# A change to a kernel

A Trainium2 kernel in raw Bass. Each change is traced through the code before it is run; then its result is given, and at the end why.

## The inputs

From the reference program:

~~~python
kernel_name = 'mk_early_fusion_d2_tok_img512_r4_1bf166'
~~~

The reference program's inputs, by name, type and shape:

~~~text
x: float32 [32, 3, 96, 96]
txt: float32 [32, 77, 128]
L0_tok_W_main: float32 [64, 768]
L0_tok_b_main: float32 [64]
L0_tok_W_sx: float32 [16, 768]
L0_tok_b_sx: float32 [16]
L0_tok_W_sy: float32 [16, 768]
L0_tok_b_sy: float32 [16]
L0_tok_ln_g: float32 [128]
L0_tok_ln_b: float32 [128]
L0_attn_qkv1_w: float32 [128, 384]
L0_attn_qkv2_w: float32 [128, 384]
L0_attn_proj_w: float32 [128, 128]
L0_attn_conv1_w: float32 [16, 6]
L0_attn_conv1_b: float32 [16]
L0_attn_conv2_w: float32 [4, 16]
L0_attn_conv2_b: float32 [4]
L0_attn_chain_logit: float32 []
L0_ffn_Wg: float32 [128, 8]
L0_ffn_W1: float32 [8, 128, 256]
L0_ffn_b1: float32 [8, 256]
L0_ffn_W2: float32 [8, 256, 128]
L0_ffn_b2: float32 [8, 128]
L1_attn_Wq: float32 [128, 128]
L1_attn_bq: float32 [128]
L1_attn_Wk: float32 [128, 128]
L1_attn_bk: float32 [128]
L1_attn_Wv: float32 [128, 128]
L1_attn_bv: float32 [128]
L1_attn_Wo: float32 [128, 128]
L1_attn_bo: float32 [128]
L1_attn_rel_k: float32 [137, 16]
L1_attn_rel_v: float32 [137, 16]
L1_ffn_router_w: float32 [128, 8]
L1_ffn_router_b: float32 [8]
L1_ffn_Wi: float32 [8, 128, 512]
L1_ffn_Wh: float32 [8, 128, 512]
L1_ffn_b: float32 [8, 512]
L1_ffn_Wo: float32 [8, 128, 128]
L1_ffn_bo: float32 [8, 128]
~~~

## The kernel

This version passes the check below. Parts that the changes do not touch are left out, as marked.

~~~python
from contextlib import ExitStack, contextmanager
import numpy as np
import concourse.bass as bass
from concourse import mybir
F32 = mybir.dt.float32
F16 = mybir.dt.float16
ALU = mybir.AluOpType
ACT = mybir.ActivationFunctionType
AX_X = mybir.AxisListType.X
B = 32
NT = 36
TX = 77
N = NT + TX
D = 128
H = 8
# ... lines 16 to 44 left out
def over_banks(ps, bank, banks, parts, width):
    return ps[0:parts, bank:bank + banks, 0:HB * width].rearrange("p k (h n) -> p k h n", h=HB)
# ... lines 47 to 49 left out
def after(engine, sem, count):
    if count > 0:
        engine.wait_ge(sem, count)
def ln_tiles(ph, tag, parts):
    return {n: ph.sb(f"{tag}_{n}", [parts, B, 6] if n == "stats" else [parts, B])
            for n in ("stats", "sum", "diff", "var", "std", "rstd", "offset")}
def ln_variance(dve, steps, t, images, var_ready):
    st = t["stats"][:, images]
    dve.tensor_tensor(t["sum"][:, images], st[:, :, 1], st[:, :, 4], ALU.add).then_inc(steps.sem, 1)
    dve.tensor_tensor(t["diff"][:, images], st[:, :, 1], st[:, :, 4], ALU.subtract).then_inc(steps.sem, 1)
    steps.n += 2
    steps.done(dve.tensor_tensor(t["var"][:, images], st[:, :, 2], st[:, :, 5], ALU.add))
    steps.done(dve.scalar_tensor_tensor(t["diff"][:, images], t["diff"][:, images], D / 4.0, t["diff"][:, images], ALU.mult, ALU.mult))
    dve.tensor_tensor(t["var"][:, images], t["diff"][:, images], t["var"][:, images], ALU.add).then_inc(var_ready, 1)
# ... lines 64 to 69 left out
def norm_and_turn(nc, name, h, hT, ps, ident, eps, hn=None, gate=None, gate_in=None, gate_count=0):
    M, G, BY_ACT = 8, B // 8, 6
    BY_DVE = M - BY_ACT
    with Phase(nc, name) as ph:
# ... lines 74 to 80 left out
        with ph.block() as block:
# ... lines 82 to 129 left out
            def _(act):
# ... lines 131 to 135 left out
                for g in range(G):
# ... lines 137 to 142 left out
                    for k in range(2 * g, 2 * g + 2):
                        act.wait_ge(s["turned"], k + 1)
                        act.activation(hT[:, 4 * k:4 * k + 4, :], ps[:, k, 0:4 * N].rearrange("p (b n) -> p b n", n=N),
                                       ACT.Copy).then_inc(s["moved"], 1)
                act.wait_ge(s["moved"], B // 4)
def front(nc, h, hT, ps, ident, eps, dram, next_loads, w_chain, next_in):
    CW, M, G, PARTS = 14, 8, B // 8, 4
    COLS = M * NT
    with Phase(nc, "front") as ph:
# ... lines 152 to 165 left out
        with ph.block() as block:
# ... lines 167 to 228 left out
            def _(act):
# ... lines 230 to 251 left out
                def move_rows(g):
                    for half in range(2):
                        act.wait_ge(s["row_turned"], 2 * g + half + 1)
                        b = M * g + 4 * half
                        act.activation(hT[:, b:b + 4, :], ps[:, 6 + half, 0:4 * N].rearrange("p (b n) -> p b n", n=N),
                                       ACT.Copy).then_inc(s["hT_ready"], 1)
# ... lines 258 to 289 left out
                    x = tok[:, g % 2]
                    dve.tensor_tensor(x, x, gain[:].unsqueeze(1).broadcast_to([NT, M, D]), ALU.mult).then_inc(s["gained"], 1)
                def shifts(g):
                    dve.wait_ge(s["gained"], g + 1)
                    dve.tensor_tensor(h[0:NT, images(g), :], tok[:, g % 2], shift[:].unsqueeze(1).broadcast_to([NT, M, D]),
                                      ALU.add).then_inc(s["h_ready"], 1)
                dve.wait_ge(s["small_in"], 48)
                for g in range(G + 1):
                    if g < G:
                        tok_stats(g)
                        ln_variance(dve, tok_steps, tok_ln, images(g), s["tok_var"])
                    if g:
                        dve.wait_ge(s["h_ready"], g)
                        dve.wait_ge(txt_in[g - 1], 16)
                        row_stats(g - 1, range(0, 3))
                    if g < G:
                        dve.wait_ge(s["tok_std"], g + 1)
                        ln_scale(dve, tok_steps, tok_ln, images(g), s["tok_scale"])
                    if g:
                        row_stats(g - 1, range(3, M))
                        dve.wait_ge(s["row_stats"], M * g)
                        ln_variance(dve, row_steps, row_ln, images(g - 1), s["row_var"])
                    if g < G:
                        gains(g)
                    if g:
                        dve.wait_ge(s["row_std"], g)
                        ln_scale(dve, row_steps, row_ln, images(g - 1), s["row_scale"])
                    if g < G:
                        shifts(g)
def logic_attention(nc, h, hT, ps, ident, eps, dram, room):
    W = H * N
    R, G, C = 16, 7, 6
    RING, SAVED = 8, 5
    UNITS, STEPS, PAIRS = 15, 8, 4
# ... lines 324 to 330 stand in the diff
        w_m, w_n = sb("w_m", [D, 2, 128]), sb("w_n", [D, 2, 128])
        w_v, w_out = sb("w_v", [D, 2 * D]), sb("w_out", [D, D])
        which, half_mask = sb("which", [128, 2]), sb("half_mask", [128, 2])
        key_hot, w1_rows = sb("key_hot", [128, 4]), sb("w1_rows", [128, 16])
        g_hot, w2_rows = sb("g_hot", [128, 8]), sb("w2_rows", [128, 4])
        b1, b2, w_chain = sb("b1", [128, 1]), sb("b2", [128, 1]), sb("w_chain", [N, 1])
        one, tiny = sb("one", [128, 1]), sb("tiny", [128, 1])
        w1, w2 = sb("w1", [128, 4, 16]), sb("w2", [128, 4, 4, 2])
        w_gate = sb("w_gate", [D, 8])
        loads = [(w_m, "la_w_m"), (w_n, "la_w_n"), (w_v, "la_w_v"), (w_out, "la_w_out"), (which, "la_which"),
                 (half_mask, "ra_half_mask"), (key_hot, "la_key_hot"), (w1_rows, "la_w1_rows"), (g_hot, "la_g_hot"),
                 (w2_rows, "la_w2_rows"), (b1, "la_b1"), (b2, "la_b2"), (w_gate, "ec_w_gate")]
        ALL_IN = 16 * (len(loads) + 1)
        consts_in = ph.sem("consts_in")
        front(nc, h, hT, ps, ident, eps, dram, loads, w_chain, consts_in)
        q, k = sb("q", [128, 2, 2 * N]), sb("k", [128, 2 * N])
        V1 = sb("V1", [N, 5, D])
        P, PT = room[:].rearrange("p (b i h n) -> p b i h n", b=2, i=2, h=H), sb("PT", [N, 2, W])
        rows, ln = room[:, 0:B * D].rearrange("p (b d) -> p b d", b=B), ln_tiles(ph, "ln", N)
        S, ST = sb("S", [N, 4, 2, W]), sb("ST", [N, 2, W])
        Cr, Cl = sb("Cr", [N, 3, W]), sb("Cl", [N, W])
        pairs, left = sb("pairs", [128, RING, W]), sb("left", [32, 2, W])
        hid, opened = sb("hid", [128, 4, 2, HALF]), sb("opened", [128, 2, 2, HALF])
        gate = sb("gate", [N, 4, W])
        diff, soft = sb("diff", [N, W]), sb("soft", [N, W])
        mix, ET = sb("mix", [N, 2, W]), sb("ET", [N, W])
        T, ych, yT = sb("T", [N, D]), sb("ych", [128, 4, N]), sb("yT", [128, N])
        top, total, inv = sb("top", [N, 2, H]), sb("total", [N, 2 * H]), sb("inv", [N, 2 * H])
        mix_top, mix_total, mix_inv = sb("mix_top", [N, H]), sb("mix_total", [N, H]), sb("mix_inv", [N, H])
        names = ("zeroed act_setup dve_setup qk_made qk_ready S_made half_made S_out ST_out top_ready shifted "
                 "conv_made hid_ready gate_made opened_ready PT_made PT1_out PT2_out V_made V_ready prod_made tail_made ln_ready tail_logged "
                 "T_ready chain_made ych_step ych_ready ET_made ET_ready base_made y_step yT_ready out_made added "
                 "P_raised sum_step inv_ready P_ready mix_step gates_used two_terms mix_top_step mixed E_raised E_step "
                 "E_inv E_ready diff_ready abs_ready abs_raised soft_logged soft_ready "
# ... lines 365 to 372 left out
        def ok(b):
            return 0 <= b < B
        def col(i):
            return slice(i * N, (i + 1) * N)
        def two(x):
            return x.rearrange("p (k c) -> p k c", k=2)
        def banks(bank, parts=N):
            return ps[0:parts, bank:bank + 2, 0:HALF]
# ... lines 381 to 390 left out
        with ph.block() as block:
            @block.sync
            def _(sp):
# ... lines 394 to 420 left out
                for p in range(-3, B):
# ... lines 422 to 424 left out
                        sp.wait_ge(ln_saved[n % 2], 64 * (n // 2 + 1))
                        maps_in(n, 0)
                        last_row_in(n)
                        for g in range(1, 4):
                            maps_in(n, g)
                    if ok(p):
                        gates_out(p, 0)
                    if ok(n):
                        maps_in(n, 4)
                        maps_in(n, 5)
                    if ok(p):
                        gates_out(p, 1)
                    if ok(z):
                        sp.wait_ge(s["ST_out"], 2 * z + 2)
                        save(z, 2, ST[:], S_saved)
                    if ok(n):
                        maps_in(n, 6)
                    if ok(p):
                        gates_out(p, 2)
                    if ok(z):
                        sp.wait_ge(s["S_out"], 2 * z + 2)
                        save(z, 0, S[:, z % 4], S_saved)
                    if ok(p):
                        gates_out(p, 3)
                    if ok(f):
                        sp.wait_ge(s["ln_ready"], 2 * f + 1)
                        save(f, 4, Cr[:, f % 3:f % 3 + 1], ln_saved)
                        sp.wait_ge(s["ln_ready"], 2 * f + 2)
                        sp.wait_ge(s["tail_logged"], f + 1)
                        save(f, 5, Cl[:].unsqueeze(1), ln_saved)
            @block.gpsimd
            def _(pool):
                pool.memset(left[:], 0.0).then_inc(s["zeroed"], 1)
                for p in PERIODS:
# ... lines 459 to 473 stand in the diff
                            if i == 0:
                                after(pool, s["tail_made"], z - 1)
                            pool.tensor_tensor(P[:, z % 2, i, :, 0:N], by_head(S[:, z % 4, i]), per_head(top[:, i]),
                                               ALU.subtract).then_inc(s["shifted"], 1)
                    if ok(m):
                        pool.wait_ge(s["E_inv"], m + 1)
                        x = by_head(mix[:, m % 2])
                        pool.tensor_tensor(x, x, per_head(mix_inv[:]), ALU.mult).then_inc(s["E_ready"], 1)
            @block.tensor
            def _(pe):
                def conv(c, g):
                    slot = (G * c + g) % RING
                    if g == G:
                        pe.wait_ge(left_in[c % 2], 16 * (c // 2 + 1))
                    else:
                        pe.wait_ge(ring[slot], 16 * ((G * c + g) // RING + 1))
                    for i in range(4 if g < G else 1):
                        u = 2 * g + i // 2
                        if i == 0 and g == 0:
                            after(pe, s["hid_ready"], UNITS * c)
                            pe.wait_ge(s["ln_ready"], 2 * min(c + 2, B))
                        elif i % 2 == 0 and g:
                            pe.wait_ge(s["hid_ready"], UNITS * c + u - 1)
                        rows = slice(32 * i, 32 * i + 32)
                        for hf in range(2):
                            x = slice(hf * HALF, (hf + 1) * HALF)
                            mm = pe.matmul(ps[64 * hf:64 * hf + 64, CA + i, 0:HALF], w1[rows].rearrange("p r o -> p (r o)"),
                                           left[:, c % 2, x] if g == G else pairs[rows, slot, x], start=True, stop=True)
                        if i % 2 or g == G:
                            mm.then_inc(s["conv_made"], 1)
                def gates(c, g):
                    if g % 2 == 0:
                        after(pe, s["opened_ready"], PAIRS * c + g // 2)
# ... lines 507 to 514 left out
                def score(z, i, part):
                    if part == 0:
                        if i == 0:
                            pe.wait_ge(s["qk_ready"], z + 1)
                            after(pe, s["ych_ready"], z - 1)
                            after(pe, s["added"], z - 5)
                        elif i < 3:
                            pe.wait_ge(s["ST_out"], 2 * z + i)
                        else:
                            pe.wait_ge(s["S_out"], 2 * z + 1)
                    else:
                        pe.wait_ge(s["half_made"], 4 * z + i + 1)
                    for t in range(2):
                        for bank in range(2):
                            j = 2 * part + bank
                            rows = slice(32 * j, 32 * j + 32)
                            sides = k[rows, col(t)], q[rows, i % 2, col(t)]
                            mm = pe.matmul(ps[0:N, X + bank, col(2 * t + part)], *(sides if i < 2 else sides[::-1]),
                                           start=True, stop=True)
                    mm.then_inc(s["S_made"] if part else s["half_made"], 1)
                def turn_softmax(f, i):
                    pe.wait_ge(s["P_ready"], 2 * f + i + 1)
                    after(pe, s["ln_ready"], 2 * f)
                    for hd in range(H):
                        tr = pe.transpose(ps[0:N, (CB, CA)[i] + hd // HB, col(hd % HB)], P[:, f % 2, i, hd, 0:N], ident[0:N, 0:N])
                    tr.then_inc(s["PT_made"], 1)
# ... lines 541 to 543 left out
                def right_product(f):
                    pe.wait_ge(s["PT1_out"], f + 1)
                    for hd in range(H):
                        mm = pe.matmul(ps[0:N, CB + hd // HB, col(hd % HB)], PT[:, 0, col(hd)], P[:, f % 2, 1, hd, 0:N],
                                       start=True, stop=True)
                    mm.then_inc(s["prod_made"], 1)
                def left_product(f):
                    pe.wait_ge(s["PT2_out"], f + 1)
                    pe.wait_ge(s["V_ready"], f + 1)
                    for hd in range(H):
                        bank, at = (CA + hd // 3, hd % 3) if hd < FIRST else (X, hd - FIRST)
                        mm = pe.matmul(ps[0:N, bank, at * PV:(at + 1) * PV], PT[:, 1, col(hd)], P[:, f % 2, 0, hd, :],
# ... lines 556 to 572 left out
                def chain(b):
                    pe.wait_ge(s["tail_logged"], b + 1)
                    attend(X, T[:], PT[:, 0]).then_inc(s["chain_made"], 1)
# ... lines 576 to 582 left out
                    after(pe, s["opened_ready"], PAIRS * min(b - 3, B))
                    for side, w in enumerate((w_n, w_m)):
                        for t in range(2):
                            mm = pe.matmul(ps[:, GA, col(2 * side + t)], w[:, t, :], hT[:, b, :], start=True, stop=True)
                    mm.then_inc(s["qk_made"], 1)
                def output(e):
                    pe.wait_ge(s["yT_ready"], e + 1)
                    pe.matmul(ps[0:N, Y, 256:256 + D], yT[:], w_out[:], start=True, stop=True).then_inc(s["out_made"], 1)
                def turn_rows(k):
                    pe.wait_ge(s["rows_ready"], k + 1)
                    if k == 0:
                        pe.wait_ge(s["hid_ready"], UNITS * B)
                    elif k == 4:
                        pe.wait_ge(s["ET_ready"], B)
                    elif k == 6:
                        pe.wait_ge(s["ych_ready"], B)
                    elif k == 7:
                        pe.wait_ge(s["added"], B)
                    for i in range(4):
                        tr = pe.transpose(ps[:, k, i * N:(i + 1) * N], rows[:, 4 * k + i, :], ident[0:N, 0:N])
                    tr.then_inc(s["rows_turned"], 1)
                def gate_rows(k):
                    pe.wait_ge(s["rows_moved"], k + 1)
                    for i in range(4):
                        mm = pe.matmul(ps[0:N, k, 4 * N + 8 * i:4 * N + 8 * i + 8], hT[:, 4 * k + i, :], w_gate[:], start=True, stop=True)
                    mm.then_inc(s["gated"], 1)
                pe.wait_ge(consts_in, ALL_IN)
                pe.wait_ge(s["dve_setup"], 6)
                for p in PERIODS:
                    e, f = p - 2, p + 2
                    for g in range(STEPS):
                        if g == 0 and ok(p + 1):
                            chain(p + 1)
                        if ok(p):
# ... lines 617 to 625 stand in the diff
                        turn_softmax(f, 0)
                        turn_softmax(f, 1)
                        values(f)
                        right_product(f)
                    if ok(e):
                        turn_mix(e)
                    if p == B:
                        for four in range(4):
                            turn_rows(four)
                            if four >= 2:
                                gate_rows(four - 2)
                    if ok(f):
                        left_product(f)
                    if ok(e):
                        base(e)
                    if ok(p + 4):
                        project(p + 4)
                    if ok(e):
                        output(e)
                for four in range(4, 8):
                    turn_rows(four)
                    gate_rows(four - 2)
                gate_rows(6)
                gate_rows(7)
                pe.wait_ge(s["gated"], 8)
            @block.scalar
            def _(act):
                def units(c, u):
                    act.wait_ge(s["conv_made"], UNITS * c + u + 1)
                    if u >= 4:
                        act.wait_ge(s["gate_made"], STEPS * c + (u - 4) // 2 + 1)
                    else:
                        after(act, s["gate_made"], STEPS * c - (1 if u < 2 else 0))
                    bank, n = (CA, CB)[u % 2], 2 if u < 2 * G else 1
                    act.activation(hid[:, u % 4, 0:n], ps[:, bank:bank + n, 0:HALF], ACT.Gelu_apprx_tanh, bias=b1[:])\
                       .then_inc(s["hid_ready"], 1)
                def open_gates(c, pair):
                    act.wait_ge(s["gate_made"], STEPS * c + 2 * pair + 2)
                    after(act, gates_in[pair % 2], 64 * ((PAIRS * c + pair) // 2))
                    act.activation(opened[:, pair % 2], ps[:, GA:GA + 2, 0:HALF], ACT.Tanh, bias=b2[:], scale=0.5)\
                       .then_inc(s["opened_ready"], 1)
                def turned_scores(z, i):
                    act.wait_ge(s["S_made"], 4 * z + i + 1)
# ... lines 669 to 678 stand in the diff
                def raise_scores(z):
                    act.wait_ge(s["shifted"], 2 * z + 2)
                    x = P[:, z % 2].rearrange("p i h n -> p (i h) n")[:, :, 0:N]
                    act.activation(x, x, ACT.Exp).then_inc(s["P_raised"], 1)
                def raise_difference(c):
                    act.wait_ge(s["abs_ready"], c + 1)
                    act.activation(soft[:], soft[:], ACT.Exp, scale=-1.0).then_inc(s["abs_raised"], 1)
                def softplus(c):
                    act.wait_ge(s["abs_raised"], c + 1)
                    act.activation(soft[:], soft[:], ACT.Ln, bias=one[0:N]).then_inc(s["soft_logged"], 1)
                def log_right(f):
                    act.wait_ge(s["prod_made"], 2 * f + 1)
                    act.activation(two(Cr[:, f % 3]), banks(CB), ACT.Ln, bias=tiny[0:N]).then_inc(s["ln_ready"], 1)
                def log_left(f):
                    act.wait_ge(s["T_ready"], 2 * f + 1)
                    if f >= 1:
                        act.wait_ge(ln_saved[(f - 1) % 2], 64 * ((f - 1) // 2 + 1))
                    x = ps[0:N, CA:CA + 2, 0:3 * PV].rearrange("p k (h n) -> p k h n", n=PV)
                    act.activation(Cl[:, 0:FIRST * N].rearrange("p (k h n) -> p k h n", k=2, n=N), x[:, :, :, 0:N],
                                   ACT.Ln, bias=tiny[0:N]).then_inc(s["ln_ready"], 1)
                    act.wait_ge(s["T_ready"], 2 * f + 2)
                    x = ps[0:N, X, 0:2 * PV].rearrange("p (h n) -> p h n", n=PV)
                    act.activation(Cl[:, FIRST * N:W].rearrange("p (h n) -> p h n", n=N), x[:, :, 0:N],
                                   ACT.Ln, bias=tiny[0:N]).then_inc(s["tail_logged"], 1)
                def root(n, images):
                    act.wait_ge(s["row_var"], n + 1)
                    act.activation(ln["std"][:, images], ln["var"][:, images], ACT.Sqrt, bias=eps[0:N], scale=1.0 / D)\
                       .then_inc(s["row_std"], 1)
                def scale_rows(k):
                    act.wait_ge(s["row_scale"], 1 if 4 * k < EARLY else 2)
                    if k == 0:
                        act.wait_ge(s["tail_made"], B)
                    for b in range(4 * k, 4 * k + 4):
                        a = act.activation(rows[:, b, :], h[:, b, :], ACT.Identity, bias=ln["offset"][:, b:b + 1],
                                           scale=ln["rstd"][:, b:b + 1])
                    a.then_inc(s["rows_ready"], 1)
                def move_rows(k):
                    act.wait_ge(s["rows_turned"], k + 1)
                    act.activation(hT[:, 4 * k:4 * k + 4, :], ps[:, k, 0:4 * N].rearrange("p (b n) -> p b n", n=N),
                                   ACT.Copy).then_inc(s["rows_moved"], 1)
                act.wait_ge(consts_in, ALL_IN)
                signal(act, act.activation(w_chain[:], w_chain[:], ACT.Tanh, scale=0.5), s["act_setup"], 1)
                act.wait_ge(s["dve_setup"], 6)
                for p in PERIODS:
                    m, f, z = p - 1, p + 2, p + 3
                    for u in range(UNITS):
                        if ok(p):
                            units(p, u)
                            if u in (5, 9, 13):
                                open_gates(p, (u - 5) // 4)
                        if ok(z) and u in (1, 5):
# ... lines 730 to 737 stand in the diff
                            if k < 3:
                                scale_rows(k + 1)
                            move_rows(k)
                    if p <= B:
                        act.preload_act_table_set("natural_log_exp_and_others")
                    if ok(m):
                        raise_mix(m)
                    if ok(z):
                        raise_scores(z)
                    if ok(p):
                        raise_difference(p)
                    if ok(f):
                        log_right(f)
                    if ok(f):
                        log_left(f)
                    if ok(p):
                        softplus(p)
                    if p < B - 1:
                        act.preload_act_table_set("gelu_apprx_tanh_and_others")
                    if p == B - 1:
                        root(0, slice(0, EARLY))
                for k in range(4, 7):
                    scale_rows(k)
                for k in range(4, 7):
                    move_rows(k)
                root(1, slice(EARLY, B))
                scale_rows(7)
                move_rows(7)
                act.wait_ge(s["rows_moved"], 8)
            @block.vector
            def _(dve):
                def sums(f):
                    dve.wait_ge(s["P_raised"], f + 1)
# ... lines 771 to 774 left out
                def chained(b):
                    dve.wait_ge(s["chain_made"], b + 1)
# ... lines 777 to 779 left out
                def softplus(m):
                    dve.wait_ge(s["soft_logged"], m + 1)
                    dve.wait_ge(s["diff_ready"], m + 1)
                    dve.scalar_tensor_tensor(soft[:], diff[:], 0.0, soft[:], ALU.max, ALU.add).then_inc(s["soft_ready"], 1)
                def straight_scores(z, i):
                    dve.wait_ge(s["S_made"], 4 * z + i + 3)
                    x = S[:, z % 4, i]
                    if i == 0:
                        after(dve, s["mix_step"], 5 * (z - 3))
                    signal(dve, dve.tensor_copy(as_scored(x), scored()), s["S_out"], 2 * z + i + 1)
                    if i == 0:
                        after(dve, s["shifted"], 2 * z)
                    dve.tensor_reduce(top[:, i], by_head(x), AX_X, ALU.max).then_inc(s["top_ready"], 1)
                def mixing(m, i):
                    A = mix[:, m % 2]
                    S1, S2, chain = S[:, m % 4, 0], S[:, m % 4, 1], Cr[:, m % 3]
                    if i == 1:
                        for j in range(2):
                            dve.wait_ge(gates_in[j], 128 * (m + 1))
                        after(dve, s["ET_made"], m - 1)
                        done = dve.scalar_tensor_tensor(A, gate[:, 2], -0.5, gate[:, 0], ALU.mult, ALU.add)
                    elif i == 2:
                        dve.wait_ge(s["soft_ready"], m + 1)
                        done = dve.scalar_tensor_tensor(soft[:], gate[:, 1], 1.0, soft[:], ALU.add, ALU.mult)
                    elif i == 3:
                        done = dve.scalar_tensor_tensor(chain, gate[:, 3], 1.0, chain, ALU.add, ALU.mult)
                    elif i == 4:
                        dve.wait_ge(s["mix_step"], 5 * m + 3)
                        done = dve.scalar_tensor_tensor(A, A, 0.5, S2, ALU.add, ALU.mult)
                    elif i == 5:
                        dve.wait_ge(s["mix_step"], 5 * m + 4)
                        done = dve.scalar_tensor_tensor(A, S1, 2.0, A, ALU.mult, ALU.add)
                    done.then_inc(s["mix_step"], 1)
                    if i == 3:
                        dve.wait_ge(s["mix_step"], 5 * m + 3)
# ... lines 815 to 820 stand in the diff
                    dve.tensor_reduce(mix_top[:], by_head(A), AX_X, ALU.max).then_inc(s["mix_top_step"], 1)
                def mix_shift(m):
                    A = by_head(mix[:, m % 2])
# ... lines 824 to 829 stand in the diff
                    dve.wait_ge(s["PT_made"], 2 * f + 2)
                    after(dve, s["chain_made"], f)
                    dve.tensor_copy(two(PT[:, 1]), banks(CA)).then_inc(s["PT2_out"], 1)
                def values(f):
                    dve.wait_ge(s["V_made"], f + 1)
                    dve.tensor_copy(V1[:, f % 5], ps[0:N, X, 0:D])
                    after(dve, s["tail_made"], f - 1)
                    dve.tensor_copy(P[:, f % 2, 0, :, N:PV], ps[0:N, X, D:2 * D].rearrange("p (h d) -> p h d", d=DK)).then_inc(s["V_ready"], 1)
                def mix_total_of(m):
                    dve.wait_ge(s["E_raised"], m + 1)
                    signal(dve, dve.tensor_reduce(mix_total[:], by_head(mix[:, m % 2]), AX_X, ALU.add), s["E_step"], m + 1)
                    after(dve, s["E_ready"], m)
                    dve.reciprocal(mix_inv[:], mix_total[:]).then_inc(s["E_inv"], 1)
                def turned_mix(e):
                    dve.wait_ge(s["ET_made"], e + 1)
                    after(dve, s["base_made"], e)
                    dve.tensor_copy(two(ET[:]), banks(GA)).then_inc(s["ET_ready"], 1)
                def transported(f):
                    dve.wait_ge(s["prod_made"], 2 * f + 2)
                    after(dve, s["chain_made"], f)
                    dve.tensor_scalar(T[:, 0:FIRST * DK].rearrange("p (k h d) -> p k h d", k=2, d=DK),
                                      ps[0:N, CA:CA + 2, 0:3 * PV].rearrange("p k (h n) -> p k h n", n=PV)[:, :, :, N:PV],
                                      w_chain[:], None, ALU.mult).then_inc(s["T_ready"], 1)
                    dve.wait_ge(s["tail_made"], f + 1)
                    dve.tensor_scalar(T[:, FIRST * DK:D].rearrange("p (h d) -> p h d", d=DK),
                                      ps[0:N, X, 0:2 * PV].rearrange("p (h n) -> p h n", n=PV)[:, :, N:PV],
                                      w_chain[:], None, ALU.mult).then_inc(s["T_ready"], 1)
                def attended(e):
                    dve.wait_ge(s["base_made"], e + 1)
                    after(dve, s["out_made"], e)
                    dve.wait_ge(s["ych_ready"], e + 1)
                    signal(dve, dve.scalar_tensor_tensor(yT[:], ps[:, Y, col(0)], half_mask[:, 0:1], ych[:, e % 4], ALU.mult, ALU.add),
                           s["y_step"], e + 1)
                    dve.scalar_tensor_tensor(yT[:], ps[:, Y, col(1)], half_mask[:, 1:2], yT[:], ALU.mult, ALU.add).then_inc(s["yT_ready"], 1)
                def projected(b):
                    dve.wait_ge(s["qk_made"], b + 1)
                    after(dve, s["S_made"], 4 * b)
                    for i in range(2):
                        dve.tensor_scalar(q[:, i], ps[:, GA, 0:2 * N], which[:, i:i + 1], None, ALU.mult)
                    dve.tensor_copy(k[:], ps[:, GA, 2 * N:4 * N]).then_inc(s["qk_ready"], 1)
                def add_output(e):
                    dve.wait_ge(s["out_made"], e + 1)
                    dve.tensor_tensor(h[:, e, :], ps[0:N, Y, 256:256 + D], h[:, e, :], ALU.add).then_inc(s["added"], 1)
                steps = Steps(dve, s["ln_step"])
                def row_statistics(lo, hi):
                    dve.wait_ge(s["added"], hi)
                    for b in range(lo, hi):
                        dve.bn_stats(ln["stats"][:, b, :], h[:, b, :]).then_inc(s["row_stats"], 1)
                def row_variance(images):
                    dve.wait_ge(s["row_stats"], images.stop)
                    ln_variance(dve, steps, ln, images, s["row_var"])
                def row_scale(n, images):
                    dve.wait_ge(s["row_std"], n + 1)
                    ln_scale(dve, steps, ln, images, s["row_scale"])
                def setup(i, instruction):
                    signal(dve, instruction, s["dve_setup"], i)
                setup(1, dve.memset(one[:], 1.0))
                setup(2, dve.memset(tiny[:], 1e-6))
                dve.wait_ge(consts_in, ALL_IN)
                setup(3, dve.tensor_tensor(w1[:], key_hot[:].unsqueeze(2).broadcast_to([128, 4, 16]),
                                           w1_rows[:].unsqueeze(1).broadcast_to([128, 4, 16]), ALU.mult))
                setup(4, dve.tensor_tensor(w2[:], g_hot[:].rearrange("p (r k) -> p r k", k=2).unsqueeze(2).broadcast_to([128, 4, 4, 2]),
                                           w2_rows[:].unsqueeze(1).unsqueeze(3).broadcast_to([128, 4, 4, 2]), ALU.mult))
                setup(5, dve.tensor_scalar(b2[:], b2[:], 0.5, None, ALU.mult))
                dve.wait_ge(s["act_setup"], 1)
                setup(6, dve.tensor_scalar(w_chain[:], w_chain[:], 0.5, 0.5, ALU.mult, ALU.add))
                for p in PERIODS:
                    m, c, e, f, z = p - 1, p, p - 2, p + 2, p + 3
                    if ok(p + 1):
                        chained(p + 1)
                    if ok(f):
                        sums(f)
                    if p == B:
                        row_scale(0, slice(0, EARLY))
                    if ok(m):
# ... lines 905 to 919 stand in the diff
                    if p == B + 1:
                        row_statistics(EARLY, B - 1)
                    if ok(f):
                        turned_softmax(f)
                        values(f)
                    if ok(m):
                        mix_total_of(m)
                    if ok(e):
                        turned_mix(e)
                    if ok(f):
                        transported(f)
                    if ok(e):
                        attended(e)
                    if ok(p + 4):
                        projected(p + 4)
                    if ok(e):
                        add_output(e)
                row_statistics(B - 1, B)
                row_variance(slice(EARLY, B))
                row_scale(1, slice(EARLY, B))
def expert_choice(nc, h, hT, ps, ident, dram, room):
    E, F, TOP, PLACES = 8, 256, 2 * N // 8, 32
    HALF, Q = B // 2, 4
    GROUPS = HALF // Q
    with Phase(nc, "ec") as ph:
        sb = ph.sb
        hn = room[:, 0:B * D].rearrange("p (b d) -> p b d", b=B)
        w1, b1 = sb("w1", [D, E, F]), sb("b1", [128, E, 2])
        w2, b2 = sb("w2", [128, E, 2, D]), sb("b2", [128, E, D])
        place_no = sb("place_no", [N, PLACES])
        consts_in = ph.sem("consts_in")
        with ph.block() as block:
            @block.sync
            def _(sp):
# ... lines 954 to 975 left out
        with ph.block() as block:
# ... lines 977 to 1047 left out
            def _(act):
                def take_chosen(q):
                    act.wait_ge(s["gathered"], q + 1)
                    act.activation(chosen_x[:, q // GROUPS, :, images(q % GROUPS), :].rearrange("p e i s -> p i e s"),
                                   ps[:, 0:2, :].rearrange("p k (i e s) -> p (k i) e s", e=E, s=PLACES), ACT.Copy)\
# ... lines 1053 to 1069 left out
            def _(dve):
# ... lines 1071 to 1090 left out
                def add(q):
                    bank = 4 if q in (5, 7) else 0
                    dve.wait_ge(s["put_back"], q + 1)
                    part = h[:, images(q), :]
                    dve.tensor_tensor(part, ps[0:N, bank:bank + Q, 0:D], part, ALU.add).then_inc(s["added"], 1)
# ... lines 1096 to 1099 left out
                dve.tensor_tensor(gate[:].rearrange("p (k i) e -> p k i e", i=4), scores,
                                  by_bank.unsqueeze(3).broadcast_to([N, B // 4, 4, E]), ALU.subtract).then_inc(s["shifted"], 1)
# ... lines 1102 to 1144 left out
def relative_attention(nc, h, hT, ps, ident, eps, dram):
    J = 2 * N - 1
    W = H * N
# ... lines 1148 to 1154 left out
    with Phase(nc, "ra") as ph:
# ... lines 1156 to 1193 left out
        def slot(part, t):
            return slice((2 * part + t) * N, (2 * part + t + 1) * N)
        def by_head(x):
            return x.rearrange("p (h n) -> p h n", h=H)
        with ph.block() as block:
            @block.sync
            def _(sp):
                sp.wait_ge(s["scores_made"], B)
                for part in (slice(0, N - 1), slice(N - 1, N)):
                    sp.dma_start(rel_v[part], dram["ra_rel_v"][part]).then_inc(s["tables_in"], 16)
# ... lines 1204 to 1214 left out
            def _(pe):
# ... lines 1216 to 1235 left out
                def distances(b):
                    if b >= SETS:
                        pe.wait_ge(s["raised"], b - SETS + 1)
                    for bank in range(2):
                        for part in range(2):
                            for t in range(2):
                                pe.matmul(ps[0:N, 2 * (b % SETS) + bank, slot(part, t)], weights[:, 4 * part + 2 * bank + t, b, :],
                                          ident[0:N, 0:N], start=(part == 0 and t == 0), stop=False, skip_group_check=True)
                def scores(b, part):
                    if part:
                        pe.wait_ge(s["half_made"], b + 1)
                    for t in range(2):
                        for bank in range(2):
                            j = 2 * part + bank
                            rows4 = slice(32 * j, 32 * j + 32)
                            mm = pe.matmul(ps[0:N, 2 * (b % SETS) + bank, slot(part, t)], q[rows4, t, b, :], kT[rows4, b, :],
                                           start=False, stop=True, skip_group_check=True)
                    mm.then_inc(s["scores_made"] if part else s["half_made"], 1)
                def turn(b):
# ... lines 1255 to 1257 left out
                    for hd in range(H):
                        part, bank, t = hd // 4, hd // 2 % 2, hd % 2
                        place_of = 4 * bank + 2 * part + t
# ... lines 1261 to 1351 left out
            def _(act):
# ... lines 1353 to 1360 left out
                for u in range(CHUNKS):
                    act.wait_ge(s["far_made"], u + 1)
                    act.activation(*far_out(u, 0), ACT.Copy).then_inc(s["far_act"], 1)
# ... lines 1364 to 1376 left out
                for v in range(0, 15, 2):
                    if v == 8:
                        act.wait_ge(s["pick_made"], 1)
                        for r in range(2):
                            a = act.activation(*placed(0, r), ACT.Copy)
                        a.then_inc(s["pick_act"], 1)
                    act.wait_ge(s["y2_made"], v + 1)
                    act.activation(*far_values_out(v), ACT.Copy).then_inc(s["y2_act"], 1)
                act.wait_ge(s["pick_made"], 2)
                for r in range(2):
                    a = act.activation(*placed(1, r), ACT.Copy)
                a.then_inc(s["pick_act"], 1)
            @block.vector
            def _(dve):
# ... lines 1391 to 1414 left out
                def add(c):
                    dve.wait_ge(s["out_made"], c + 1)
                    part = h[:, Q4 * c:Q4 * c + Q4, :]
                    dve.tensor_tensor(part, ps[0:N, 3 * (c % 2) + 2, :].rearrange("p (b d) -> p b d", d=D), part,
# ... lines 1419 to 1455 left out
def lstm_experts(nc, h, hT, ps, ident, eps, dram, out):
# ... lines 1457 to 1466 left out
    with Phase(nc, "ls") as ph:
# ... lines 1468 to 1512 left out
        with ph.block() as block:
            @block.sync
            def _(sp):
# ... lines 1516 to 1541 left out
                def result(t):
                    sp.wait_ge(s["y_added"], t + 1)
                    for part in halves:
                        sp.dma_start(out[t, part], h[part, t, :]).then_inc(s["rows_out"], 16)
# ... lines 1546 to 1629 left out
            def _(act):
                def masks_out(g):
                    act.wait_ge(s["m_turned"], g + 1)
                    ks, n = (slice(1, 4), 3) if g else (slice(0, 1), 1)
                    act.activation(turned_m[:, ks, 0:N], ps[:, 6, 0:n * N].rearrange("p (k n) -> p k n", k=n), ACT.Copy)\
                       .then_inc(s["m_ready"], 1)
                def weights_out(g):
                    act.wait_ge(s["w_turned"], g + 1)
                    ks, n, at = (slice(1, 4), 3, 0) if g else (slice(0, 1), 1, 256)
                    act.activation(turned_w[:, ks, :], ps[:, 6, at:at + n * N].rearrange("p (k n) -> p k n", k=n), ACT.Copy)\
# ... lines 1640 to 1643 left out
                def hT_high(c):
                    lo, hi = PARTS_OF[c]
                    act.activation(by_part[:, 0, lo:hi, 0:N], hT[:, lo:hi, :], ACT.Copy).then_inc(s["hT_high"], 1)
# ... lines 1647 to 1656 left out
                def high_part(q):
                    act.wait_ge(s["state_ready"], q + 1)
                    act.activation(state_parts[:, 0, q % P * 2:q % P * 2 + 2].rearrange("p e c -> p (e c)"), state[:],
                                   ACT.Copy).then_inc(s["high_ready"], 1)
                hT_high(0)
                act.wait_ge(w_in_loaded, 16)
                for p in range(P):
                    act.activation(w_in_parts[:, 0, pair_of(p)], w_in[:, pair_of(p)], ACT.Copy).then_inc(s["w_in_high"], 1)
# ... lines 1665 to 1670 left out
                for q in range(P * T):
# ... lines 1672 to 1688 left out
                    if t == 0:
                        if p == 0:
                            act.wait_ge(w_rec_loaded, 16)
                        act.activation(w_rec_parts[:, 0, pair_of(p)], w_rec[:, pair_of(p)], ACT.Copy).then_inc(s["w_rec_high"], 1)
# ... lines 1693 to 1703 left out
            def _(dve):
# ... lines 1705 to 1735 left out
                def low_part(q):
# ... lines 1737 to 1739 left out
                    dve.tensor_tensor(pair[1], state[:], pair[0], ALU.subtract).then_inc(s["low_ready"], 1)
# ... lines 1741 to 1773 left out
                def chosen(g, k):
                    at = steps_of(g)
                    picked = dve.tensor_tensor(mask[:, at, :, k], pick[:, at], wide(late[:, at], at), ALU.is_equal)
                    if k == 1:
                        signal(dve, picked, s["masks_ready"], g + 1)
                        dve.tensor_tensor(gap[:, at], best[:, 1, at], best[:, 0, at], ALU.subtract).then_inc(s["gap_ready"], 1)
# ... lines 1780 to 1790 left out
                def hT_low(c):
                    lo, hi = PARTS_OF[c]
                    dve.wait_ge(s["hT_high"], c + 1)
                    signal(dve, dve.tensor_tensor(by_part[:, 1, lo:hi, 0:N], hT[:, lo:hi, :], by_part[:, 0, lo:hi, 0:N], ALU.subtract),
                           s["hT_low"], c + 1)
                def w_in_low(p):
                    dve.wait_ge(s["w_in_high"], p + 1)
                    dve.tensor_tensor(w_in_parts[:, 1, pair_of(p)], w_in[:, pair_of(p)], w_in_parts[:, 0, pair_of(p)], ALU.subtract)\
                       .then_inc(s["w_in_low"], 1)
                def w_rec_low(p):
                    dve.wait_ge(s["w_rec_high"], p + 1)
                    dve.tensor_tensor(w_rec_parts[:, 1, pair_of(p)], w_rec[:, pair_of(p)], w_rec_parts[:, 0, pair_of(p)], ALU.subtract)\
# ... lines 1803 to 1861 left out
def build(nc, dram, out):
    with ExitStack() as ctx:
# ... lines 1864 to 1881 left out
        with nc.sbuf_tensor("weights_or_rows", [N, 4 * H * (N + DK)], F32) as room:
# ... lines 1883 to 1974 left out
~~~

## The check

Each version is built for the chip and then run in the instruction-level simulator with its race detector on. The run must end, and the outputs must be finite and agree with the reference within bounds. A version can fail by a data race, a semaphore race, a deadlock, NaN or inf, wrong values, a read of memory that it has not written, or a refusal by the build. The simulator fills memory that was never written with NaN and refuses most reads of bytes that still belong to an earlier tile. The race detector takes semaphore waits and drains, with what follows from them, as order. Queue order serves between TensorE's matmuls and transposes, except in the row-tile case below; on another engine it does not order a compute instruction's write after an earlier compute instruction's read, whatever the distance. It also counts as data races, when nothing orders them, two engines on one PSUM bank and 32-partition quadrant, reads included; two matmuls from different row tiles of one tiling mode into one bank and quadrant; and two Pool instructions in which different Q7 cores both read or both write the same 16 partitions, the cores being counted from each operand's start partition. A wait on an engine's compute instruction covers its earlier compute instructions. Most reads of SBUF or PSUM bytes last written under another tensor's name are refused, padding included.

## Change 1, to the kernel above

~~~diff
--- before.py
+++ after.py
@@ -324,7 +324,7 @@
     HALF = HB * N
     PV, FIRST = N + DK, 6
     CA, CB, GA, X, Y = 0, 2, 4, 6, 7
-    SCORED = (0, 2, 4, 6)
+    SCORED = {0: ((0, 0), (0, 1)), 1: ((1, 0),), 2: ((1, 1),), 3: ((2, 0),), 4: ((2, 1),), 5: ((3, 0),), 6: ((3, 1),)}
     maps = nc.dram_tensor("la_maps", (SAVED, N, C, W), F32, kind="Internal").ap()
     with Phase(nc, "la") as ph:
         sb = ph.sb
@@ -459,15 +459,11 @@
                     m, c, f, z = p - 1, p, p + 2, p + 3
                     if ok(f):
                         pool.wait_ge(s["inv_ready"], f + 1)
+                        if ok(c):
+                            pool.wait_ge(s["abs_ready"], c + 1)
                         for i in range(2):
                             x = P[:, f % 2, i, :, 0:N]
                             pool.tensor_tensor(x, x, per_head(inv[:, i * H:(i + 1) * H]), ALU.mult).then_inc(s["P_ready"], 1)
-                    if ok(c):
-                        after(pool, s["soft_ready"], c)
-                        pool.tensor_tensor(diff[:], S[:, c % 4, 1], S[:, c % 4, 0], ALU.subtract).then_inc(s["diff_ready"], 1)
-                    if ok(m):
-                        pool.wait_ge(s["mix_step"], 5 * m + 3)
-                        pool.tensor_tensor(soft[:], soft[:], Cr[:, m % 3], ALU.add).then_inc(s["two_terms"], 1)
                     if ok(z):
                         for i in range(2):
                             pool.wait_ge(s["top_ready"], 2 * z + i + 1)
@@ -617,9 +613,9 @@
                             conv(p, g)
                         if ok(p) and g:
                             gates(p, g - 1)
-                        if ok(p + 3) and g in SCORED:
-                            score(p + 3, SCORED.index(g), 0)
-                            score(p + 3, SCORED.index(g), 1)
+                        if ok(p + 3):
+                            for i, part in SCORED.get(g, ()):
+                                score(p + 3, i, part)
                     if ok(p):
                         gates(p, 7)
                     if ok(f):
@@ -669,10 +665,6 @@
                     if i == 0 and z >= 1:
                         act.wait_ge(S_saved[(z - 1) % 2], 64 * ((z - 1) // 2 + 1))
                     act.activation(as_scored(ST[:, i]), scored(), ACT.Copy).then_inc(s["ST_out"], 1)
-                def turned_softmax(f):
-                    act.wait_ge(s["PT_made"], 2 * f + 1)
-                    after(act, s["chain_made"], f)
-                    act.activation(two(PT[:, 0]), banks(CB), ACT.Copy).then_inc(s["PT1_out"], 1)
                 def raise_mix(m):
                     act.wait_ge(s["mixed"], m + 1)
                     act.activation(mix[:, m % 2], mix[:, m % 2], ACT.Exp, scale=0.5).then_inc(s["E_raised"], 1)
@@ -730,8 +722,6 @@
                             turned_scores(z, u // 5)
                     if ok(p):
                         open_gates(p, 3)
-                    if ok(f):
-                        turned_softmax(f)
                     if p == B:
                         scale_rows(0)
                         for k in range(4):
@@ -815,6 +805,8 @@
                         dve.sem_inc(s["gates_used"], 1)
                 def mix_sum(m):
                     A = mix[:, m % 2]
+                    dve.wait_ge(s["mix_step"], 5 * m + 3)
+                    dve.tensor_tensor(soft[:], soft[:], Cr[:, m % 3], ALU.add).then_inc(s["two_terms"], 1)
                     dve.wait_ge(s["two_terms"], m + 1)
                     dve.wait_ge(s["mix_step"], 5 * m + 5)
                     signal(dve, dve.tensor_tensor(A, A, soft[:], ALU.add), s["mix_top_step"], 2 * m + 1)
@@ -824,6 +816,8 @@
                     dve.wait_ge(s["mix_top_step"], 2 * m + 2)
                     dve.tensor_tensor(A, A, per_head(mix_top[:]), ALU.subtract).then_inc(s["mixed"], 1)
                 def absolute(c):
+                    after(dve, s["soft_ready"], c)
+                    dve.tensor_tensor(diff[:], S[:, c % 4, 1], S[:, c % 4, 0], ALU.subtract).then_inc(s["diff_ready"], 1)
                     dve.wait_ge(s["diff_ready"], c + 1)
                     dve.scalar_tensor_tensor(soft[:], diff[:], -1.0, diff[:], ALU.mult, ALU.max).then_inc(s["abs_ready"], 1)
                 def turned_softmax(f):
@@ -905,15 +899,14 @@
                         softplus(m)
                         for i in range(1, 6):
                             mixing(m, i)
-                    if ok(z):
-                        straight_scores(z, 0)
                     if ok(m):
                         mix_sum(m)
                         mix_shift(m)
-                    if ok(z):
-                        straight_scores(z, 1)
                     if ok(c):
                         absolute(c)
+                    if ok(z):
+                        straight_scores(z, 0)
+                        straight_scores(z, 1)
                     if p == B - 1:
                         row_statistics(0, EARLY)
                         row_variance(slice(0, EARLY))
~~~

### Trace

1. The diff, in order.
   - `SCORED` becomes a dict from step g to (i, part) pairs. The PE loop uses `SCORED.get(g, ())`, with PSUM banks X, X+1 and semaphores `half_made`, `S_made`.
   - Pool gains a wait on `abs_ready` before it scales P, and loses the `diff` subtraction (`soft_ready` wait, `diff_ready` increment) and the `soft += Cr` add (`mix_step` wait, `two_terms` increment).
   - ACT loses the function `turned_softmax` (waits `PT_made`, `chain_made`; copies banks CB to `PT[:, 0]`; increments `PT1_out`) and its call.
   - DVE `mix_sum` gains the `soft += Cr` add, and `absolute` gains the subtraction.
   - In the DVE period loop `straight_scores(z, 0)` and `(z, 1)` move behind `absolute`.

2. The score schedule. At p = -3, z = 0. Step g=0 issues (0,0) and (0,1); g=1 and g=2 issue (1,0) and (1,1); g=3 and g=4 issue (2,0) and (2,1); g=5 and g=6 issue (3,0) and (3,1). All eight pairs occur once, in the old order. Do the two parts from different row tiles meet in bank X? Part 0 uses j=0,1 and part 1 uses j=2,3. Part 1 begins with `pe.wait_ge(s["half_made"], 4 * z + i + 1)`, which for z=0, i=1 is 2, exactly the second `half_made` increment. Matmuls of `conv` and `gates` now fall between the parts, but the wait stands in front of part 1 itself. Part 0 of i=2 waits for `ST_out` at 2, and of i=3 for `S_out` at 1, so the preceding copy out of X is finished. That holds.

3. The moved `diff` subtraction. Its writer and reader are now both DVE. The lines are `after(dve, s["soft_ready"], c)`, the subtraction with `diff_ready`, then `dve.wait_ge(s["diff_ready"], c + 1)`. Is the write of `diff` ordered after the previous read in `softplus(m)`? With c=5, m=4, the wait is `soft_ready` >= 5, met by the fifth softplus, issued earlier in the same period. The read-after-write is covered by the `diff_ready` wait; the Trainium skill's VectorE page says that a same-engine read-after-write needs a semaphore, and one is there. The operands are SBUF fp32 tensors with `[N, W]` shapes, legal on DVE.

4. The moved `soft += Cr`. At m=4 it waits for `mix_step` >= 23. `mixing` gives one increment for each i from 1 to 5, so 23 covers i=1, 2, 3 of m=4: `soft` and Cr are both finished. The next reader waits for `two_terms` >= 5. Is Cr[:, m % 3] overwritten early by ACT? `log_right(f)` with f = m+3 = 7 runs in period p=5, behind `raise_mix(4)`, which waits for `mixed` >= 5, and that DVE instruction follows the `two_terms` wait. Ordered. `absolute(5)` then overwrites `soft`, after `mix_shift(4)` has waited for `mix_top_step` >= 10, beyond the read of `soft` signalled at 9.

5. S slots and the reordered scores. `straight_scores(z, 0)` writes S[:, z % 4] after `mix_step` >= 5(z-3). For z=8 that is 25, all of m=4, the last user of slot 0. The DVE subtraction on slot 0 at c=4 was waited on through `diff_ready` >= 5. `top[:, 0]` is protected by `shifted` >= 2z. Nothing opens here.

6. Pool's new wait. At c=0, f=2, Pool waits for `abs_ready` >= 1 before scaling P. DVE reaches `absolute(0)` after `sums(2)`, and m=-1 is skipped; `sums` waits for `P_raised`, whose ACT producer `raise_scores` depends on `shifted` from the earlier period. No instruction between there needs `P_ready` of f=2 on DVE. In a middle trip c=5, `absolute(5)` follows `mix_sum(4)`, whose inputs are the softplus of the previous period and loaded gates. No cycle shows in the printed lines.

7. The removed ACT copy. The deleted block held two waits, the write of `PT[:, 0]` and `then_inc(s["PT1_out"], 1)`. Who takes this over? DVE's own function of the same name, adjacent to the hunk, reads in full:
   `dve.wait_ge(s["PT_made"], 2 * f + 2)`, `after(dve, s["chain_made"], f)`, `dve.tensor_copy(two(PT[:, 1]), banks(CA)).then_inc(s["PT2_out"], 1)`.
   It copies only banks CA into `PT[:, 1]` and raises only `PT2_out`. No added line in the diff names `PT1_out` or writes `PT[:, 0]`. Pool cannot stand in: the Trainium skill's PSUM page says that GpSimd cannot access PSUM.

8. Is the semaphore still waited on? Yes. PE has `right_product(f)`: `pe.wait_ge(s["PT1_out"], f + 1)`, still called in every period with `ok(f)`. Run by hand: at p=-2, f=0. `turn_softmax(0, 0)` and `(0, 1)` follow the two `P_ready` increments, `PT_made` reaches 2, `values(0)` runs, then `right_product(0)` waits for `PT1_out` >= 1. The count stays at 0, since its printed producer is gone. Every later PE instruction sits behind that wait in its queue.

9. Who waits in turn? ACT's `log_right(0)` waits for `prod_made` >= 1, raised first by `right_product(0)`. DVE's `transported(0)` waits for `prod_made` >= 2, raised by `left_product(0)`, behind the blocked wait. So PE, ACT and DVE all stop in period p=-2, and then Pool and SP for want of their counts. A middle f and f=31 are never reached. Could an unprinted line raise `PT1_out`? The removed one gave exactly one increment per f, matching f + 1, so a second producer would have exceeded the count in the passing code's scheme; no printed line hints at one.

10. Could another failure come earlier? In periods up to p=-2 projections, scores, shift, exponent, sums, scaling and transposes run; `diff`, `soft` and mixing begin at p=0. Steps 2 and 5 found their order intact. The unwritten `PT[:, 0]` would be read by `right_product(0)`, but the wait stands ahead of that read. The forecast is a stop at PE's `PT1_out` wait, certain on every schedule: a hang.

Verdict before the run: it deadlocks (chance of passing: 3 in 100).

### Result

The version deadlocked.

~~~text
DeadlockException: Deadlock detected!
simulate(): machine quiescent with 45 timeline(s) still parked — deadlock:
  core 0 I-10677: parked on SemWait { wait: SyncWait { sync_type: semaphore, id: 123, ant_name: Some("la_prod_made"), wait_mode: sem_ge_imm, wait_value: Some(1), wait_reg: None }, receive_overhead_ns: 8 }
  core 0 I-13300: parked on SemWait { wait: SyncWait { sync_type: semaphore, id: 123, ant_name: Some("la_prod_made"), wait_mode: sem_ge_imm, wait_value: Some(2), wait_reg: None }, receive_overhead_ns: 7 }
  core 0 I-2381: parked on SemWait { wait: SyncWait { sync_type: semaphore, id: 140, ant_name: Some("la_inv_ready"), wait_mode: sem_ge_imm, wait_value: Some(2), wait_reg: None }, receive_overhead_ns: 35 }
[cut]
~~~

## Trying a fix

Steps 7 to 9 found it. The shown waits fit: `la_prod_made` at 1 is `log_right(0)`, at 2 `transported(0)`, `la_inv_ready` at 2 Pool's f=1; PE's `PT1_out` wait is cut off. The repair gives DVE's `turned_softmax` the missing copy of CB.

~~~diff
--- before.py
+++ after.py
@@ -824,4 +824,5 @@
                     dve.wait_ge(s["PT_made"], 2 * f + 2)
                     after(dve, s["chain_made"], f)
+                    dve.tensor_copy(two(PT[:, 0]), banks(CB)).then_inc(s["PT1_out"], 1)
                     dve.tensor_copy(two(PT[:, 1]), banks(CA)).then_inc(s["PT2_out"], 1)
                 def values(f):
~~~

`PT1_out` again gets one increment per f. `PT_made` at 2f+2 covers both transposes, which PE issues before `right_product(f)`, and `chain_made` at f covers the last readers of `PT[:, 0]`. PE rewrites CB only after `PT1_out`, so no new bank overlap appears. The moved mixing and scores never ran far and could hide a second fault, perhaps in the left-out waits of `values`, but the printed order holds. Chance of passing: 88 in 100.

The patched version passed the check.

The run confirms the cause and the patch, in the simulator only (not run on a chip). The patch cures the fault: the CB copy and its `PT1_out` increment are back, and the copy now runs on DVE. PE's `values` stands between the transposes and `right_product`, and its lines are left out; that it leaves CB alone is inferred from DVE's `values`, which reads bank X. It gives up one overlap: `PT_made` at 2f+2 holds the CB copy behind the CA transposes too. ACT could also hold the copy, at the price of that move. No moved hunk was tested alone.

## Why change 1 failed

The deciding rule comes from the code: a wait whose count nothing raises never ends. Before the change, ACT's `turned_softmax` raised `PT1_out` once per f, behind its copy of banks CB, so `right_product(f)` found both its count and its data. Raising the count alone would not have been a cure. A chip would hang too (not run); the Trainium skill's page on hangs lists unsatisfiable waits as a cause.

The trace in hindsight. The forecast was right, and steps 7 and 8 decided it. Step 9 named the two waits on `prod_made` that the message prints.

One detail is false: step 10 lets mixing begin at p=0, but `mixing(m, i)` has m = p - 1 and so begins at p=1; the stop at p=-2 comes before either. Recounted: `mix_step` 23 for m=4, `mix_top_step` 9 and 10, `mix_step` 25 for z=8, `half_made` 2 for z=0, i=1.

Step 9 argued that no left-out line raises `PT1_out`; the stop bears this out. The second raise of `prod_made` lies in left-out lines of `left_product`, though its consumer's count implies it. The patched version keeps the moved arithmetic and score order, and so supports steps 2 to 6 in the simulator only.

To carry over. When a change moves work from one engine to another, check that every removed `then_inc` that a wait still counts on, and every removed write that a line still reads, is made somewhere else, and follow each remaining wait on that semaphore; a function of the same name on the new engine may do only half the work.
